# A change to a kernel

A Trainium2 kernel in raw Bass for eight cores. Each change is traced through the code before it is run; then its result is given, and at the end why.

## The inputs

The reference program's inputs, by name, type and shape, before any split over the cores:

~~~text
x: float32 [16, 128, 256]
ctx_2048: float32 [16, 128, 256]
mask_1x1x2048x2048_if1: int32 [1, 1, 256, 256]
mask_BxS2_bk0: bool [16, 128]
L0_attn_slope_rate: float32 [16, 1, 1]
L0_attn_w_qkv: float32 [6144, 256]
L0_attn_w_gate: float32 [2048, 256]
L0_attn_w_out: float32 [256, 2048]
L0_attn_norm_w: float32 [2048]
L0_xattn_wq: float32 [128, 128]
L0_xattn_bq: float32 [128]
L0_xattn_wk: float32 [128, 128]
L0_xattn_bk: float32 [128]
L0_xattn_wv: float32 [128, 128]
L0_xattn_bv: float32 [128]
L0_xattn_wo: float32 [128, 128]
L0_xattn_bo: float32 [128]
L0_ffn_gate_w: float32 [8, 256]
L0_ffn_shared_wg: float32 [352, 256]
L0_ffn_shared_wu: float32 [352, 256]
L0_ffn_shared_wd: float32 [256, 352]
L0_ffn_exp_wg: float32 [8, 176, 256]
L0_ffn_exp_wu: float32 [8, 176, 256]
L0_ffn_exp_wd: float32 [8, 256, 176]
L1_attn_Wq: float32 [256, 2048]
L1_attn_Wk: float32 [256, 1024]
L1_attn_Wv: float32 [256, 1024]
L1_attn_Wg: float32 [256, 8]
L1_attn_Wc: float32 [2048, 256]
L1_attn_bc: float32 [256]
L1_xattn_wq: float32 [256, 2048]
L1_xattn_wk: float32 [256, 512]
L1_xattn_wv: float32 [256, 512]
L1_xattn_wo: float32 [2048, 256]
L1_xattn_wk_ctx: float32 [256, 512]
L1_xattn_wv_ctx: float32 [256, 512]
L1_xattn_q_norm_w: float32 [128]
L1_xattn_k_norm_w: float32 [128]
L1_ffn_W_router: float32 [256, 8]
L1_ffn_W_gate: float32 [256, 688]
L1_ffn_W_up: float32 [256, 688]
L1_ffn_W_down: float32 [688, 256]
L1_ffn_sA_gate: float32 [256, 8]
L1_ffn_sB_gate: float32 [8, 688]
L1_ffn_sA_up: float32 [256, 8]
L1_ffn_sB_up: float32 [8, 688]
L1_ffn_sA_down: float32 [688, 8]
L1_ffn_sB_down: float32 [8, 256]
L1_ffn_A_gate: float32 [8, 256, 8]
L1_ffn_B_gate: float32 [8, 8, 688]
L1_ffn_A_up: float32 [8, 256, 8]
L1_ffn_B_up: float32 [8, 8, 688]
L1_ffn_A_down: float32 [8, 688, 8]
L1_ffn_B_down: float32 [8, 8, 256]
L1_ffn_expert_bias: float32 [8]
L2_attn_Wq: float32 [256, 32, 64]
L2_attn_bq: float32 [32, 64]
L2_attn_Wk: float32 [256, 8, 64]
L2_attn_bk: float32 [8, 64]
L2_attn_Wv: float32 [256, 8, 64]
L2_attn_bv: float32 [8, 64]
L2_attn_Wo: float32 [32, 64, 256]
L2_attn_bo: float32 [256]
L2_attn_sinks: float32 [32]
L2_ffn_A: float32 [8, 64, 256]
L2_ffn_Bw: float32 [8, 256, 64]
L2_ffn_Wg: float32 [8, 256]
L3_attn_Ws: float32 [256, 32]
L3_attn_Wa: float32 [256, 32]
L3_attn_Wo: float32 [256, 256]
L3_attn_bo: float32 [256]
L3_ffn_gate_w: float32 [16, 256]
L3_ffn_w1: float32 [16, 352, 256]
L3_ffn_w2: float32 [16, 256, 176]
L3_ffn_shared_w1: float32 [704, 256]
L3_ffn_shared_w2: float32 [256, 352]
~~~

## The kernel

This version passes the check below. Parts that the changes do not touch are left out, as marked.

~~~python
from contextlib import ExitStack
import concourse.bass as bass
import numpy as np
from concourse import mybir
F32 = mybir.dt.float32
F32R = mybir.dt.float32r
I32 = mybir.dt.int32
U8 = mybir.dt.uint8
ALU = mybir.AluOpType
ACT = mybir.ActivationFunctionType
AX = mybir.AxisListType.X
P = 128
B = 2
D = 256
KD = D // P
N = B * P
# ... lines 17 to 33 left out
class Core:
    def __init__(self, nc, ctx, dram):
# ... lines 36 to 41 left out
        self.bank = [ctx.enter_context(nc.psum_tensor(f"bank{i}", [P, 512], F32)) for i in range(8)]
        self.bank_n = [b[:, 0:N] for b in self.bank]
# ... lines 44 to 55 left out
        self.ident = self.constant("ident")
    def sb(self, name, shape, dt=F32, ctx=None):
        return (ctx or self.ctx).enter_context(self.nc.sbuf_tensor(name, shape, dt))
    def sem(self, name):
        self.sems_used += 1
        return self.shared_sems[self.sems_used - 1]
# ... lines 62 to 69 left out
    def weights(self, name):
        base = WEIGHT_BASE.get(name, 0)
        out = {}
        for part, lo, hi in WEIGHT_PARTS[name]:
            out[part] = self.arena[:, base + lo:base + hi]
        return out
    def load(self, eng, name):
# ... lines 77 to 79 left out
        if name == "L0a":
            first = width - HEAD_PAIRS * PAIR_SIZE + 6 * P
            pieces = [(self.first_loaded, first), (self.pair_loaded[0], PAIR_SIZE - 6 * P)]
            lo = 0
            for loaded, size in pieces + [(self.pair_loaded[r], PAIR_SIZE) for r in range(1, HEAD_PAIRS)]:
                eng.dma_start(self.arena[:, base + lo:base + lo + size], self.dram["w_L0a"][:, lo:lo + size]).then_inc(loaded, 16)
                lo += size
            return
        eng.dma_start(self.arena[:, base:base + width], self.dram[f"w_{name}"]).then_inc(self.weights_loaded[name], 16)
    def work(self, name):
        return self.carver(self.arena, *WORK[name])
    def exact_work(self):
        return self.carver(self.exact_parts, 0, EXACT_SIZE)
    def carver(self, area, lo, hi):
        taken = [lo]
        def carve(*shape):
            size = int(np.prod(shape))
            a = area[:, taken[0]:taken[0] + size]
            taken[0] += size
            assert taken[0] <= hi, (taken[0], hi)
            if len(shape) == 2:
                return a.rearrange("p (a b) -> p a b", a=shape[0])
            if len(shape) == 3:
# ... lines 103 to 114 stand in the diff
    return a.bitcast(F32R)
# ... lines 116 to 122 stand in the diff
        s["stats_done"], s["mv_done"], s["rstd_done"], s["xn_done"], s["turned"], s["features_done"])
    turned_bank = [core.bank[b][:, 0:D].rearrange("p (k t) -> p k t", k=KD) for b in range(B)]
    of_sequence = lambda a, b: a[:, :, b * P:(b + 1) * P]
    def vector(dve):
        nc.vector.memset(half, -0.5)
        dve.wait_ge(core.x_loaded, 16)
        nc.vector.bn_stats(stats[:, 0, :], core.x[:, 0, :]).then_inc(stats_done, 1)
        for b in range(B):
            dve.wait_ge(stats_done, b + 1)
            nc.vector.bn_aggr(mv[:, b, :], stats[:, b, :]).then_inc(mv_done, 1)
            if b + 1 < B:
                nc.vector.bn_stats(stats[:, b + 1, :], core.x[:, b + 1, :]).then_inc(stats_done, 1)
            dve.wait_ge(mv_done, b + 1)
            nc.vector.tensor_scalar(rstd[:, b:b + 1], mv[:, b, 1:2], LN_EPS, None, ALU.add).then_inc(s["eps_done"], 1)
        for b in range(B):
            dve.wait_ge(rstd_done, b + 1)
# ... lines 139 to 144 stand in the diff
                nc.vector.tensor_tensor(exact(of_sequence(s["xl"], b)), turned_bank[b], of_sequence(s["xh"], b),
                                        ALU.subtract).then_inc(features_done, 1)
    def gpsimd(pool):
        for b in range(B):
            pool.wait_ge(s["eps_done"], b + 1)
            nc.gpsimd.tensor_tensor(rstd[:, b:b + 1], rstd[:, b:b + 1], half[:, b:b + 1], ALU.pow).then_inc(rstd_done, 1)
    def tensor(pe):
        pe.wait_ge(core.const_loaded, 16)
        keep_clock(core)
        for b in range(B):
            pe.wait_ge(xn_done, b + 1)
            for k in range(KD):
                last = nc.tensor.transpose(turned_bank[b][:, k, :], xn[:, b, k * P:(k + 1) * P], core.ident)
            last.then_inc(turned, 1)
    def scalar(act):
        for b in range(B):
            act.wait_ge(turned, b + 1)
            if "xh" in s:
                nc.scalar.activation(exact(of_sequence(s["xh"], b)), turned_bank[b], ACT.Copy).then_inc(s["xh_done"], 1)
            else:
                nc.scalar.activation(core.xnT[:, :, b, :], turned_bank[b], ACT.Copy).then_inc(features_done, 1)
    return vector, gpsimd, tensor, scalar
def norm_state(core, name, carve, turn_to_features=True, exact_carve=None):
    names = ["stats_done", "mv_done", "eps_done", "rstd_done", "xn_done", "turned", "features_done"]
    s = {n: core.sem(f"{name}_{n}") for n in names + (["xh_done"] if exact_carve else [])}
# ... lines 170 to 177 left out
class SplitWeights:
    def __init__(self, core, name, weights, exact_carve):
        self.nc, self.weights, self.width = core.nc, weights, weights.shape[1] // KD
        self.high, self.low = exact_carve(KD * self.width), exact_carve(KD * self.width)
        self.high_done, self.done = core.sem(f"{name}_high_done"), core.sem(f"{name}_split_done")
    def split(self, dve):
        self.nc.vector.tensor_copy(exact(self.high), self.weights).then_inc(self.high_done, 1)
        dve.wait_ge(self.high_done, 1)
        self.nc.vector.tensor_tensor(exact(self.low), self.weights, self.high, ALU.subtract).then_inc(self.done, 1)
    def multiply(self, pe, out, s):
        pe.wait_ge(self.done, 1)
        columns = lambda part, k: exact(part[:, k * self.width:(k + 1) * self.width])
# ... lines 190 to 199 left out
                last = self.nc.tensor.matmul(out[:, b, :], exact(s["xl"])[:, k, b * P:(b + 1) * P], columns(self.high, k),
                                             start=False, stop=(k == KD - 1), skip_group_check=True)
        return last
def lightning_attention(core):
# ... lines 204 to 208 left out
    QKG, V = 3 * KD * P, KD * 2 * P
    AT = {"qkg0": (0, QKG), "v": (QKG, QKG + V), "qkg1": (QKG + V, 2 * QKG + V), "out": (2 * QKG + V, 2 * QKG + 2 * V)}
    SLOTS = 2
    block = core.sublayer()
    sem = lambda name: core.sem(f"L0a_{name}")
    carve, exact_carve = core.work("L0a"), core.exact_work()
    s = norm_state(core, "L0a", carve, exact_carve=exact_carve)
    xh, xl = exact(s["xh"]), exact(s["xl"])
    wh, wl = exact_carve(SLOTS, 2 * QKG + 2 * V), exact_carve(SLOTS, 2 * QKG + 2 * V)
# ... lines 218 to 223 left out
    q_bank, k_bank, _, g_bank, s_bank, o_bank = core.bank_n[0:6]
    v_bank, y_bank = core.bank[2][:, :], core.bank[6][:, :]
    def high(r, part):
        lo, hi = AT[part]
        return exact(wh[:, r % SLOTS, lo:hi])
    def low(r, part):
# ... lines 230 to 232 left out
    wh_done, wl_qkg_done, wl_vo_done = sem("wh_done"), sem("wl_qkg_done"), sem("wl_vo_done")
    q_made, k_made, v_made, g_made = sem("q_made"), sem("k_made"), sem("v_made"), sem("g_made")
# ... lines 235 to 238 left out
    ssq_made, msq_done, rms_done, y_made = sem("ssq_made"), sem("msq_done"), sem("rms_done"), sem("y_made")
    n_vector, n_gpsimd, n_tensor, n_scalar = normalise(core, s)
    over_tokens = lambda a: a.rearrange("p (b t) -> p b t", b=B)
    @block.gpsimd
    def _(pool):
        nc.gpsimd.memset(zeros, 0.0)
        n_gpsimd(pool)
        def rest(r, part):
            pool.wait_ge(wh_done, 4 * r + (2 if part == "v" else 4))
            lo, hi = AT[part]
            nc.gpsimd.tensor_tensor(low(r, part), pairs[:, r, lo:hi], wh[:, r % SLOTS, lo:hi],
                                    ALU.subtract).then_inc(wl_vo_done, 1)
# ... lines 251 to 284 left out
        for step in range(H + 2):
# ... lines 286 to 381 left out
        for step in range(H + 1):
# ... lines 383 to 415 left out
        def rest(h):
            lo, hi = AT[f"qkg{h % 2}"]
            dve.wait_ge(wh_done, 4 * (h // 2) + (1 if h % 2 == 0 else 3))
            nc.vector.tensor_tensor(low(h // 2, f"qkg{h % 2}"), pairs[:, h // 2, lo:hi], wh[:, h // 2 % SLOTS, lo:hi],
                                    ALU.subtract).then_inc(wl_qkg_done, 1)
# ... lines 421 to 449 left out
def channel_cross_attention(core):
# ... lines 451 to 453 left out
    SM, PT = 6, 12
# ... lines 455 to 458 left out
    SCALE = 1.0 / float(np.sqrt(np.float32(C)))
    w = core.weights("L0x")
    block = core.sublayer()
    sem = lambda name: core.sem(f"L0x_{name}")
    carve = core.work("L0x")
# ... lines 464 to 467 left out
    exact_carve = core.exact_work()
# ... lines 469 to 479 left out
    bank = core.bank
# ... lines 481 to 494 left out
    inverted, oT_done, y_made, y_added = sem("inverted"), sem("oT_done"), sem("y_made"), sem("y_added")
    n_vector, n_gpsimd, _, _ = normalise(core, s, tokens=q_all)
    both = lambda a: a.rearrange("p b d -> p (b d)")
# ... lines 498 to 522 left out
    def _(pe):
# ... lines 524 to 565 left out
        for step in range(made_at(SEQS - 1) + 6):
# ... lines 567 to 598 left out
            if step >= O_LAG and (step - O_LAG) % 2 == 0 and step <= made_at(SEQS - 1):
# ... lines 600 to 606 left out
                for kh in range(2):
                    for g in range(4):
                        left = v_one[:, m % 2, kh, 32 * g:32 * g + 32] if part == 0 else v_mask(n)
# ... lines 610 to 620 left out
    def _(act):
        act.wait_ge(core.weights_loaded["L0x"], 16)
        for i in range(B):
            act.wait_ge(proj_made, i + 1)
            bias = w["bk"] if i == 0 else w["bq"]
# ... lines 626 to 639 left out
        for step in range(UNITS + PT_LAG):
# ... lines 641 to 653 left out
            if step < UNITS:
# ... lines 655 to 658 left out
                for half in range(2):
                    last = nc.scalar.activation(probs[:, u % SM, half * D:(half + 1) * D],
                                                sm[:, u % SM, half * D:(half + 1) * D], ACT.Exp,
                                                bias=peak_neg[:, u % SM, half:half + 1], scale=-1.0)
                last.then_inc(exp_done, 1)
    @block.vector
    def _(dve):
# ... lines 666 to 687 left out
        for j in range(B // 2):
            dve.wait_ge(v_made, j + 1)
            nc.vector.tensor_tensor(v_all[:, 2 * j:2 * j + 2, :].rearrange("p b (h c) -> p (b h) c", h=2),
                                    t_bank[1][:, :].rearrange("p (a c) -> p a c", a=4), bv, ALU.add).then_inc(v_done, 1)
# ... lines 692 to 699 left out
        def add_to_x(i):
            dve.wait_ge(y_made, i + 1)
            xb = core.x[:, i, :]
            nc.vector.scalar_tensor_tensor(out=xb, in0=o_bank[i][:, 0:D], scalar=w["bo"], in1=xb,
                                           op0=ALU.add, op1=ALU.add).then_inc(y_added if i < SEQS - 1 else core.sublayer_done, 1)
        for step in range(made_at(SEQS - 1) + 8):
# ... lines 706 to 711 left out
            if 1 <= step <= UNITS:
                u = step - 1
                dve.wait_ge(masked, u + 1)
                for half in range(2):
                    part = sm[:, u % SM, half * D:(half + 1) * D]
                    last = nc.vector.tensor_tensor_reduce(out=part, in0=part, in1=fill[:, half * D:(half + 1) * D],
                                                          scale=1.0, scalar=3e38, op0=ALU.add, op1=ALU.min,
                                                          accum_out=peak_neg[:, u % SM, half:half + 1])
                last.then_inc(peak_done, 1)
            for i in range(SEQS):
                if step in (made_at(i) + 1, made_at(i) + 2):
                    invert_sums(i, step - made_at(i) - 1)
                if step == made_at(i) + 3:
                    normalise_heads(i)
                if step == made_at(i) + 7:
# ... lines 727 to 738 stand in the diff
        sem("logits_made"), sem("scored"), sem("route_step"), sem("share_done"), sem("share_turned"), sem("shareT_done"))
    logits = logits_bank[:, 0:B * E].rearrange("p (b e) -> p b e", b=B)
    gate_split = SplitWeights(core, name, gate, exact_carve)
    def logits_tensor(pe):
        gate_split.multiply(pe, logits, s).then_inc(logits_made, 1)
# ... lines 744 to 751 stand in the diff
            act.wait_ge(logits_made, 1)
            nc.scalar.activation(score, logits, ACT.Sigmoid).then_inc(scored, 1)
        else:
            act.wait_ge(step_done, 3)
# ... lines 756 to 762 stand in the diff
            done[0] += 1
# ... lines 764 to 810 stand in the diff
        step(nc.vector.tensor_copy(exact(share_parts[:, :, 0:R]), share))
        nc.vector.tensor_tensor(exact(share_parts[:, :, R:2 * R]), share, share_parts[:, :, 0:R],
                                ALU.subtract).then_inc(share_done, 1)
    return shareT, shareT_done, gate_split, (vector, logits_tensor, share_tensor, score_scalar, share_scalar)
# ... lines 815 to 845 stand in the diff
            core.load(sp, what)
# ... lines 847 to 890 stand in the diff
                out = y_bank[:, j * D:(j + 1) * D]
                nc.tensor.matmul(out, exact(hh[:, i % 2, tokens]), high, start=(i == 0 and j == 0), stop=False,
                                 skip_group_check=True)
# ... lines 894 to 905 stand in the diff
            if i == 0:
                act.wait_ge(core.weights_loaded[name], 16)
# ... lines 908 to 980 stand in the diff
    experts(core, "L0f", 8, 2, "sigmoid", 14, 11, scale=2.5, floor=1e-20)
def experts_2(core):
    experts(core, "L2f", 8, 1, "softmax", 4, 4, gated=False, scale=4.0)
def experts_3(core):
    experts(core, "L3f", 16, 6, "softmax", 25, 22)
LOADS = {"L0f": ["L1a"], "L1x": ["L1f"], "L1f": ["L2a"], "L2a": ["L2f", "L3a"], "L2x": ["L3f"], "L2f": [], "L3a": [],
         "L3x": ["L3sel"], "L3f": []}
def power_attention(core):
    nc, HQ, HK, OFFSET, EPS = core.nc, 16, 8, 6.906768, 1e-6
    SCALE = 1.0 / 128 ** 0.5
    w = core.weights("L1a")
# ... lines 992 to 995 left out
    C_SLOTS = 3
    block = core.sublayer()
    sem = lambda n: core.sem(f"L1a_{n}")
    carve, exact_carve = core.work("L1a"), core.exact_work()
    s = norm_state(core, "L1a", carve, exact_carve=exact_carve)
    xh, xl = exact(s["xh"]), exact(s["xl"])
# ... lines 1002 to 1011 left out
    on_bank, y_bank, v_bank = core.bank[4:6], (core.bank[2][:, :], core.bank[6][:, :]), core.bank[7][:, :]
# ... lines 1013 to 1015 left out
    causalT, ones = core.constant("causalT"), core.constant("ones")
    over_t = lambda m: m.unsqueeze(1).to_broadcast([P, B, P])
    by_token = lambda m: m.rearrange("p (j t) -> p j t", j=B)
    g_made, gate_step, exp0_done, soft_done, log_done, cum_made, cum_done = (
        sem("g_made"), sem("gate_step"), sem("exp0_done"), sem("soft_done"), sem("log_done"), sem("cum_made"), sem("cum_done"))
# ... lines 1021 to 1028 left out
    zh_done, zl_done, y_made, x_step = sem("zh_done"), sem("zl_done"), sem("y_made"), sem("x_step")
    n_vector, n_gpsimd, n_tensor, n_scalar = normalise(core, s)
# ... lines 1031 to 1051 left out
        for step in range(HQ + 2):
# ... lines 1053 to 1060 left out
    def _(pe):
# ... lines 1062 to 1074 left out
        for step in range(HQ + 4):
# ... lines 1076 to 1105 left out
            if step < HQ and step % 4 == 1:
# ... lines 1107 to 1111 left out
                high, low = (exact(part[:, r % 2, :]).rearrange("p (k n) -> p k n", k=KD) for part in (v_high, v_low))
                for j in range(B):
                    tokens, out = slice(j * P, (j + 1) * P), v_bank[:, j * N:(j + 1) * N]
# ... lines 1115 to 1170 left out
        nc.scalar.activation(soft, soft, ACT.Ln, bias=1.0).then_inc(soft_done, 1)
        round_v(0)
        for step in range(HQ + 2):
# ... lines 1174 to 1247 left out
        for step in range(HQ + 4):
# ... lines 1249 to 1303 left out
    sem = lambda n: core.sem(f"L1x_{n}")
    carve = core.work("L1x")
# ... lines 1306 to 1310 left out
    sums = carve(2, 24)
    qT, kT, v = carve(2, 16, P), carve(2, 4, 2 * P), carve(2, 2, 512)
    sm, probs, pT, oT = s["xn"].rearrange("p (a b) d -> p a (b d)", a=2), carve(2, 512), carve(2, 512), carve(2, 256)
    peak, peak_neg, total = carve(2, 2), carve(2, 2), carve(2, 2)
# ... lines 1315 to 1317 left out
    p_bank, x_bank, s_bank, t_bank, o_bank, y_bank = (
        core.bank[0:2], core.bank[2], core.bank[3], core.bank[4], core.bank[5], core.bank[6:8])
# ... lines 1320 to 1328 left out
    p_turned, pT_done, o_made, oT_done, y_made = (
        sem("p_turned"), sem("pT_done"), sem("o_made"), sem("oT_done"), sem("y_made"))
    n_vector, n_gpsimd, n_tensor, n_scalar = normalise(core, s)
# ... lines 1332 to 1340 left out
        for step in range(LEAD + NU):
# ... lines 1342 to 1378 left out
        for step in range(STEPS):
# ... lines 1380 to 1447 left out
        for step in range(LEAD + NU + LAG_O):
# ... lines 1449 to 1502 left out
        for step in range(LEAD + NU):
# ... lines 1504 to 1557 left out
def sink_attention(core):
# ... lines 1559 to 1571 left out
    SM = 3
    block = core.sublayer()
    sem = lambda n: core.sem(f"L2a_{n}")
    carve = core.work("L2a")
# ... lines 1576 to 1580 left out
    peak, sinks, sink_part, total = carve(2, 8), carve(32), carve(2, 8), carve(2, 8)
    p_bank, x_bank, s_bank, t_bank, o_bank, y_bank = (
        core.bank[0], core.bank[1], core.bank[2:4], core.bank[4:6], core.bank[6], core.bank[7])
# ... lines 1584 to 1590 left out
    p_turned, pT_done, o_made, oT_done, y_made, y_read, bias_added = (
        sem("p_turned"), sem("pT_done"), sem("o_made"), sem("oT_done"), sem("y_made"), sem("y_read"), sem("bias_added"))
    n_vector, n_gpsimd, n_tensor, n_scalar = normalise(core, s)
# ... lines 1594 to 1601 left out
        for step in range(STEPS):
# ... lines 1603 to 1620 left out
        for step in range(STEPS):
# ... lines 1622 to 1688 left out
        for step in range(STEPS):
# ... lines 1690 to 1713 left out
    def _(dve):
# ... lines 1715 to 1733 left out
        for step in range(STEPS):
            if step < NP:
# ... lines 1736 to 1739 left out
                else:
                    r = ROPES.index(n)
                    bias = w["bk"] if kind == "k" else w["bq"][:, 512 * int(kind[1]):512 * int(kind[1]) + 512]
# ... lines 1743 to 1777 left out
            if step == SLOT[3]:
                dve.wait_ge(s["xn_done"], B)
                nc.vector.tensor_tensor(core.x[:, :, :], core.x[:, :, :], w["bo"].unsqueeze(1).to_broadcast([P, B, D]), ALU.add).then_inc(bias_added, 1)
# ... lines 1781 to 1783 left out
def lora_experts(core):
    nc, CH, R = core.nc, 6, 72
    w = core.weights("L1f")
    IN, DOWN = 2 * KD * P, D + R
    W, SLOTS, ROUTES = IN + DOWN, 4, 9
    chunk_w = w["chunks"].rearrange("p (c f) -> p c f", c=CH)
    block = core.sublayer()
    sem = lambda n: core.sem(f"L1f_{n}")
    carve, exact_carve = core.work("L1f"), core.exact_work()
    s = norm_state(core, "L1f", carve, exact_carve=exact_carve)
    xh, xl = exact(s["xh"]), exact(s["xl"])
# ... lines 1795 to 1801 stand in the diff
    factor, low_gate, low_up, low_down = (carve(N)[0:R, :] for _ in range(4))
    silu, h = carve(2, N), carve(2, N)
    g_bank, u_bank, y_bank = core.bank_n[0:2], core.bank_n[2:4], core.bank[6]
    a_bank, b_bank, factor_bank = (core.bank_n[n][0:R, :] for n in (4, 5, 6))
    select_done, wh_done, wl_done, ah_done, al_done = (
        sem("select_done"), sem("wh_done"), sem("wl_done"), sem("ah_done"), sem("al_done"))
    low_made, factor_made, chunk_down, low_down_made = sem("low_made"), sem("factor_made"), sem("chunk_down"), sem("low_down_made")
    factor_done, low_done, low_down_done = sem("factor_done"), sem("low_done"), sem("low_down_done")
    g_made, u_made, silu_done, h_done = sem("g_made"), sem("u_made"), sem("silu_done"), sem("h_done")
    hh_done, hl_done, y_made = sem("hh_done"), sem("hl_done"), sem("y_made")
    n_vector, n_gpsimd, n_tensor, n_scalar = normalise(core, s)
    @block.sync
    def _(sp):
        for what in LOADS["L1f"]:
            core.load(sp, what)
    @block.gpsimd
    def _(pool):
        n_gpsimd(pool)
        def rest(c):
            pool.wait_ge(wh_done, c + 1)
            nc.gpsimd.tensor_tensor(exact(wl[:, c % SLOTS, :]), chunk_w[:, c, :], wh[:, c % SLOTS, :], ALU.subtract).then_inc(wl_done, 1)
        rest(0)
        pool.wait_ge(ah_done, 1)
        nc.gpsimd.tensor_tensor(exact(al), w["a_in"], ah, ALU.subtract).then_inc(al_done, 1)
# ... lines 1826 to 1828 left out
    def _(pe):
        def three_passes(bank, high, low, stop, width=P):
# ... lines 1831 to 1837 left out
        def wide(c):
            if c >= 2:
                pe.wait_ge(h_done, c - 1)
            pe.wait_ge(wl_done, c + 1)
# ... lines 1842 to 1844 left out
        def low_rank(c):
            columns = slice(c * P, (c + 1) * P)
            nc.tensor.matmul(g_bank[c % 2], w["b_gate"][0:R, columns], low_gate, start=False, stop=True).then_inc(g_made, 1)
            nc.tensor.matmul(u_bank[c % 2], w["b_up"][0:R, columns], low_up, start=False, stop=True).then_inc(u_made, 1)
        def down(c):
            pe.wait_ge(hh_done, c + 1)
            pe.wait_ge(hl_done, c + 1)
            high, low = exact(wh[:, c % SLOTS, IN:W]), exact(wl[:, c % SLOTS, IN:W])
            h_high, h_low = exact(hh[:, c % 2, :]), exact(hl[:, c % 2, :])
            nc.tensor.matmul(a_bank, high[:, D:DOWN], h_high, start=(c == 0), stop=False)
            nc.tensor.matmul(a_bank, low[:, D:DOWN], h_high, start=False, stop=False)
            last = nc.tensor.matmul(a_bank, high[:, D:DOWN], h_low, start=False, stop=(c == CH - 1))
            if c == CH - 1:
                last.then_inc(low_down_made, 1)
            for j in range(B):
                tokens, out = slice(j * P, (j + 1) * P), y_bank[:, j * D:(j + 1) * D]
                nc.tensor.matmul(out, h_high[:, tokens], high[:, 0:D], start=(c == 0 and j == 0), stop=False, skip_group_check=True)
                nc.tensor.matmul(out, h_high[:, tokens], low[:, 0:D], start=False, stop=False, skip_group_check=True)
                last = nc.tensor.matmul(out, h_low[:, tokens], high[:, 0:D], start=False, stop=False, skip_group_check=True)
            last.then_inc(chunk_down, 1)
        n_tensor(pe)
        logits_tensor(pe)
        wide(0)
        pe.wait_ge(al_done, 1)
        for bank, at in ((a_bank, 0), (b_bank, KD * R)):
            last = three_passes(bank, exact(ah[:, at:at + KD * R]), exact(al[:, at:at + KD * R]), stop=True, width=R)
        last.then_inc(low_made, 1)
        wide(1)
# ... lines 1873 to 1879 stand in the diff
                low_rank(c)
            if 1 <= c < CH - 1:
                wide(c + 1)
            if c >= 1:
                down(c - 1)
        pe.wait_ge(low_down_done, 1)
        for j in range(B):
            last = nc.tensor.matmul(y_bank[:, j * D:(j + 1) * D], low_down[:, j * P:(j + 1) * P],
                                    w["b_down"][0:R, :], start=False, stop=True, skip_group_check=True)
        last.then_inc(y_made, 1)
    @block.scalar
    def _(act):
        def round_chunk(c):
            if c >= SLOTS:
                act.wait_ge(chunk_down, c - SLOTS + 1)
            nc.scalar.activation(exact(wh[:, c % SLOTS, :]), chunk_w[:, c, :], ACT.Copy).then_inc(wh_done, 1)
        act.wait_ge(core.weights_loaded["L1f"], 16)
        round_chunk(0)
# ... lines 1898 to 1904 stand in the diff
        act.wait_ge(factor_made, 1)
        nc.scalar.copy(factor, factor_bank).then_inc(factor_done, 1)
        for c in range(CH + 1):
            if c < CH:
                act.wait_ge(g_made, c + 1)
                if c >= 2:
                    act.wait_ge(h_done, c - 1)
                nc.scalar.activation(silu[:, c % 2, :], g_bank[c % 2], ACT.Silu).then_inc(silu_done, 1)
            if c >= 1:
                act.wait_ge(h_done, c)
                if c >= 3:
                    act.wait_ge(chunk_down, c - 2)
                nc.scalar.activation(exact(hh[:, (c - 1) % 2, :]), h[:, (c - 1) % 2, :], ACT.Copy).then_inc(hh_done, 1)
# ... lines 1918 to 1920 left out
    def _(dve):
        dve.wait_ge(core.weights_loaded["L1f"], 16)
        gate_split.split(dve)
        n_vector(dve)
        for _ in r_vector(dve):
# ... lines 1926 to 1930 left out
        for c in range(CH + 1):
            if c < CH:
                dve.wait_ge(silu_done, c + 1)
                dve.wait_ge(u_made, c + 1)
                if c >= 2:
                    dve.wait_ge(hl_done, c - 1)
                nc.vector.tensor_tensor(h[:, c % 2, :], u_bank[c % 2], silu[:, c % 2, :], ALU.mult).then_inc(h_done, 1)
            if c >= 1:
                dve.wait_ge(hh_done, c)
# ... lines 1940 to 1947 left out
def token_attention(core, name):
    nc = core.nc
    own = name == "L3a"
    SCALE = 1.0 / float(np.sqrt(32)) if own else 1.0 / 16
    w = core.weights(name)
    block = core.sublayer()
    sem = lambda n: core.sem(f"{name}_{n}")
    carve = core.work(name)
    s = norm_state(core, name, carve)
    sm, pT = carve(B, P), carve(B, P)
    peak, total = carve(B), carve(B)
    s_bank, v_bank, t_bank, y_bank = core.bank[0:2], core.bank[2:4], core.bank[4:6], core.bank[6:8]
# ... lines 1960 to 1968 left out
    inverted, p_done, p_turned, pT_done, y_made, b_added = (
        sem("inverted"), sem("p_done"), sem("p_turned"), sem("pT_done"), sem("y_made"), sem("b_added"))
    n_vector, n_gpsimd, n_tensor, n_scalar = normalise(core, s)
# ... lines 1972 to 2079 left out
def column_cross_attention(core):
    nc = core.nc
    SCALE = 1.0 / 16
    block = core.sublayer()
    sem = lambda n: core.sem(f"L3x_{n}")
    carve = core.work("L3x")
# ... lines 2086 to 2088 left out
    peak, total = carve(B, 2), carve(B, 2)
    s_bank, y_bank = core.bank[2:4], core.bank[4:6]
    scores_made, peak_done, peak_negated, exp_done = sem("scores_made"), sem("peak_done"), sem("peak_negated"), sem("exp_done")
    inverted, p_done, y_made = sem("inverted"), sem("p_done"), sem("y_made")
    n_vector, n_gpsimd, _, _ = normalise(core, s, tokens=xn)
# ... lines 2094 to 2216 left out
def arrays_of(i):
    T = np.transpose
# ... lines 2219 to 2236 left out
    hidden = lambda e, sh, f: rows(wide(np.concatenate([T(e.reshape(-1, D)), T(sh)], 1), f)).reshape(P, KD, -1, P)
    down = lambda e, sh: rows(np.concatenate([e.transpose(0, 2, 1).reshape(-1, D), T(sh)], 0)).reshape(P, -1, D)
# ... lines 2239 to 2281 left out
    rank = lambda a, sh: np.concatenate([a.transpose(1, 0, 2).reshape(a.shape[1], -1), sh], 1)
# ... lines 2283 to 2301 left out
        core = Core(nc, ctx, dram)
# ... lines 2303 to 2310 left out
        for first, end in zip(PARTS, (*PARTS[1:], len(core.sublayers))):
# ... lines 2312 to 2345 left out
    shared = arrays_of(inputs)
# ... lines 2347 to 2356 left out
~~~

## The check

Each version is built for the chip and then run in the instruction-level simulator with its race detector on. The run must end, and the outputs must be finite and agree with the reference within bounds. A version can fail by a data race, a semaphore race, a deadlock, NaN or inf, wrong values, a read of memory that it has not written, or a refusal by the build. The simulator fills memory that was never written with NaN and refuses most reads of bytes that still belong to an earlier tile. The race detector takes semaphore waits and drains, with what follows from them, as order. Queue order serves between TensorE's matmuls and transposes, except in the row-tile case below; on another engine it does not order a compute instruction's write after an earlier compute instruction's read, whatever the distance. It also counts as data races, when nothing orders them, two engines on one PSUM bank and 32-partition quadrant, reads included; two matmuls from different row tiles of one tiling mode into one bank and quadrant; and two Pool instructions in which different Q7 cores both read or both write the same 16 partitions, the cores being counted from each operand's start partition. A wait on an engine's compute instruction covers its earlier compute instructions. Most reads of SBUF or PSUM bytes last written under another tensor's name are refused, padding included.

## Change 1, to the kernel above

~~~diff
--- before.py
+++ after.py
@@ -103,12 +103,12 @@
                 return a.rearrange("p (a b c) -> p a b c", a=shape[0], b=shape[1])
             return a
         return carve
-ARENA = 37212
+ARENA = 37167
 WORK = {"L0a": (0, 9000), "L0x": (0, 22300), "L0f": (0, 9000), "L1a": (0, 9000), "L1x": (0, 17250), "L1f": (24500, ARENA),
         "L2a": (17200, 33690), "L2x": (0, 4600), "L2f": (0, 4600), "L3a": (0, 4600), "L3x": (0, 4600), "L3f": (0, 4600)}
-WEIGHT_BASE = {"L0a": 9000, "L0x": 34521, "L0f": 22300, "L1a": 9000, "L1x": 24500, "L1f": 17250, "L2a": 3600,
+WEIGHT_BASE = {"L0a": 9000, "L0x": 34476, "L0f": 22300, "L1a": 9000, "L1x": 24500, "L1f": 17250, "L2a": 3600,
                "L2f": 33690, "L3a": 36270, "L3f": 4600, "L3sel": 24000}
-EXACT_SIZE = 12288
+EXACT_SIZE = 12352
 HEAD_PAIRS = 8
 PAIR_SIZE = 10 * D
 def exact(a):
@@ -116,7 +116,7 @@
 def keep_clock(core):
     for _ in range(WARM):
         core.nc.tensor.matmul(core.bank[1][:, D:D + P], core.ident, core.ident, start=True, stop=True)
-def normalise(core, s, tokens=None):
+def normalise(core, s, tokens=None, before_low=None):
     nc = core.nc
     mv, rstd, half, xn, stats = s["mv"], s["rstd"], s["half"], s["xn"], s["stats"]
     stats_done, mv_done, rstd_done, xn_done, turned, features_done = (
@@ -139,6 +139,8 @@
             out = xn[:, b, :] if tokens is None else tokens[:, b, :]
             nc.vector.tensor_scalar(out, core.x[:, b, :], mv[:, b, 0:1], rstd[:, b:b + 1],
                                     ALU.subtract, ALU.mult).then_inc(xn_done, 1)
+        if before_low is not None:
+            before_low(dve)
         if "xl" in s:
             for b in range(B):
                 dve.wait_ge(s["xh_done"], b + 1)
@@ -727,12 +729,13 @@
                     add_to_x(i)
 def router(core, name, E, top, kind, s, gate, carve, exact_carve, bias=None, scale=1.0, floor=0.0, ones=0):
     nc = core.nc
+    R, KEPT = E + ones, E + 8 - top
+    BLANK, TAKEN = -2e38, -3e38
     logits_bank, turn_bank = core.bank[7][:, 0:N], core.bank[7][:, N:2 * N]
-    R = E + ones
-    score, chosen_by, rank, total = carve(B, E), carve(B, E), carve(B, E), carve(B)
-    share = carve(B, R)
-    share_parts, shareT = exact_carve(B, 2 * R), exact_carve(N)
-    ahead = carve(B * E * (E + 1))
+    of_psum = lambda at, n: core.bank[7][:, at:at + B * n].rearrange("p (b n) -> p b n", b=B)
+    score, left, kept, share, sums = of_psum(32, E), of_psum(64, KEPT), of_psum(112, E), of_psum(144, R), core.bank[7][:, 178:178 + B]
+    listed, best, total = carve(B, KEPT), carve(B, 8), carve(B)
+    share_parts, shareT = exact_carve(B, P), exact_carve(N)
     assert kind == "sigmoid" or scale == 2.0 ** round(np.log2(scale))
     sem = lambda n: core.sem(f"{name}_{n}")
     logits_made, scored, step_done, share_done, share_turned, shareT_done = (
@@ -744,8 +747,7 @@
     def share_tensor(pe):
         pe.wait_ge(share_done, 1)
         for b in range(B):
-            last = nc.tensor.matmul(turn_bank[0:2 * R, b * P:(b + 1) * P], share_parts[:, b, :], core.ident,
-                                    start=True, stop=True)
+            last = nc.tensor.transpose(turn_bank[:, b * P:(b + 1) * P], share_parts[:, b, :], core.ident)
         last.then_inc(share_turned, 1)
     def score_scalar(act):
         if kind == "sigmoid":
@@ -756,7 +758,7 @@
             nc.scalar.activation(score, score, ACT.Exp).then_inc(scored, 1)
     def share_scalar(act):
         act.wait_ge(share_turned, 1)
-        nc.scalar.copy(exact(shareT[0:2 * R, :]), turn_bank[0:2 * R, :]).then_inc(shareT_done, 1)
+        nc.scalar.copy(exact(shareT[:, :]), turn_bank).then_inc(shareT_done, 1)
     def vector(dve):
         done = [0]
         def step(instruction):
@@ -764,47 +766,47 @@
             instruction.then_inc(step_done, 1)
             dve.wait_ge(step_done, done[0])
         each = lambda a: a.unsqueeze(2).to_broadcast([P, B, E])
-        step(nc.vector.memset(ahead, 0.0))
+        nc.vector.memset(listed[:, :, E:KEPT], BLANK)
+        step(nc.vector.memset(share_parts, 0.0))
         if kind == "softmax":
             dve.wait_ge(logits_made, 1)
             step(nc.vector.tensor_reduce(total, logits, AX, ALU.max))
             step(nc.vector.tensor_tensor(score, logits, each(total), ALU.subtract))
             dve.wait_ge(scored, 1)
-            step(nc.vector.tensor_reduce(total, score, AX, ALU.add))
-            step(nc.vector.reciprocal(total, total))
-            step(nc.vector.scalar_tensor_tensor(out=score, in0=score, scalar=scale, in1=each(total), op0=ALU.mult, op1=ALU.mult))
-        dve.wait_ge(scored, 1)
-        by = score
-        if bias is not None:
-            step(nc.vector.tensor_tensor(chosen_by, score, bias.unsqueeze(1).to_broadcast([P, B, E]), ALU.add))
-            by = chosen_by
+            step(nc.vector.tensor_reduce(sums, score, AX, ALU.add))
+            step(nc.vector.reciprocal(total, sums))
+            step(nc.vector.scalar_tensor_tensor(out=listed[:, :, 0:E], in0=score, scalar=scale, in1=each(total),
+                                                op0=ALU.mult, op1=ALU.mult))
+        else:
+            dve.wait_ge(scored, 1)
+            if bias is not None:
+                step(nc.vector.tensor_tensor(listed[:, :, 0:E], score, bias.unsqueeze(1).to_broadcast([P, B, E]), ALU.add))
+            else:
+                step(nc.vector.tensor_copy(listed[:, :, 0:E], score))
         yield
-        h = E // 2
-        while h:
-            lower, upper = (by.rearrange("p b (k n) -> p (b k) n", n=2 * h)[:, :, at:at + h] for at in (0, h))
-            blocks = ahead.rearrange("p (m r) -> p m r", r=2 * h * (E + 1))
-            against = lambda rows, columns: blocks[:, :, rows * E:(rows + h) * E].rearrange(
-                "p m (i f) -> p m i f", f=E)[:, :, :, columns:columns + h]
-            shape = [P, B * E // (2 * h), h, h]
-            along_rows = lambda v: v.unsqueeze(3).to_broadcast(shape)
-            along_columns = lambda v: v.unsqueeze(2).to_broadcast(shape)
-            nc.vector.tensor_tensor(against(h, 0), along_columns(lower), along_rows(upper), ALU.is_ge)
-            last = nc.vector.tensor_tensor(against(0, h), along_columns(upper), along_rows(lower), ALU.is_gt)
-            h //= 2
+        for b in range(B):
+            last = nc.vector.max(best[:, b, :], listed[:, b, 0:E])
         step(last)
-        step(nc.vector.tensor_reduce(rank, ahead.rearrange("p (b r) -> p b r", b=B)[:, :, 0:E * E].rearrange(
-            "p b (e f) -> p b e f", f=E), AX, ALU.add))
+        step(nc.vector.memset(best[:, :, top:8], BLANK))
+        for b in range(B):
+            last = nc.vector.match_replace(left[:, b, :], best[:, b, :], listed[:, b, :], TAKEN)
+        step(last)
         yield
         if kind == "sigmoid":
-            step(nc.vector.scalar_tensor_tensor(out=score, in0=rank, scalar=float(top), in1=score, op0=ALU.is_lt, op1=ALU.mult))
-            step(nc.vector.tensor_reduce(total, score, AX, ALU.add))
-            step(nc.vector.tensor_scalar(total, total, floor, None, ALU.add))
-            step(nc.vector.reciprocal(total, total))
-            last = nc.vector.scalar_tensor_tensor(out=share[:, :, 0:E], in0=score, scalar=scale, in1=each(total),
+            value = listed[:, :, 0:E]
+            if bias is not None:
+                value = carve(B, E)
+                step(nc.vector.tensor_copy(value, score))
+            step(nc.vector.scalar_tensor_tensor(out=kept, in0=left[:, :, 0:E], scalar=TAKEN, in1=value,
+                                                op0=ALU.is_equal, op1=ALU.mult))
+            step(nc.vector.tensor_reduce(sums, kept, AX, ALU.add))
+            step(nc.vector.tensor_scalar(sums, sums, floor, None, ALU.add))
+            step(nc.vector.reciprocal(total, sums))
+            last = nc.vector.scalar_tensor_tensor(out=share[:, :, 0:E], in0=kept, scalar=scale, in1=each(total),
                                                   op0=ALU.mult, op1=ALU.mult)
         else:
-            last = nc.vector.scalar_tensor_tensor(out=share[:, :, 0:E], in0=rank, scalar=float(top), in1=score,
-                                                  op0=ALU.is_lt, op1=ALU.mult)
+            last = nc.vector.scalar_tensor_tensor(out=share[:, :, 0:E], in0=left[:, :, 0:E], scalar=TAKEN,
+                                                  in1=listed[:, :, 0:E], op0=ALU.is_equal, op1=ALU.mult)
         if ones:
             last = nc.vector.memset(share[:, :, E:R], scale)
         step(last)
@@ -815,31 +817,39 @@
 def experts(core, name, E, top, kind, chunks, routed, gated=True, **how):
     nc = core.nc
     w = core.weights(name)
-    PARTS_IN = 2 * KD if gated else KD
-    IN = PARTS_IN * P
+    GATES = 2 if gated else 1
+    IN = GATES * KD * P
     W = IN + D
     chunk_w = w["chunks"].rearrange("p (c f) -> p c f", c=chunks)
-    select_loaded = (w["select"] if "select" in w else core.weights("L3sel")["select"])[0:2 * E, :]
+    select_loaded = w["select"] if "select" in w else core.weights("L3sel")["select"]
     order = list(range(routed, chunks)) + list(range(routed))
     shared = chunks - routed
     SLOTS, LOW_SLOTS, LAG = 5, 4, 2
+    DEEP = 2 if gated else 4
+    assert shared or chunks <= DEEP
     block = core.sublayer()
     sem = lambda n: core.sem(f"{name}_{n}")
     carve, exact_carve = core.work(name), core.exact_work()
     s = norm_state(core, name, carve, exact_carve=exact_carve)
     xh, xl = exact(s["xh"]), exact(s["xl"])
     wh, wl = exact_carve(SLOTS, W), exact_carve(LOW_SLOTS, W)
-    select = exact(exact_carve(routed * P)[0:2 * E, :])
-    first, partly, h = (carve(2, N) for _ in range(3))
+    select = exact(exact_carve(routed * P))
+    first, partly = carve(DEEP, N), carve(2, N)
     hh, hl = exact_carve(2, N), exact_carve(2, N)
     shareT, shareT_done, gate_split, (r_vector, logits_tensor, share_tensor, score_scalar, share_scalar) = router(
         core, name, E, top, kind, s, w["router"], carve, exact_carve, **how)
-    g_bank, u_bank, c_bank, y_bank = core.bank_n[0:2], core.bank_n[2:4], core.bank_n[4:6], core.bank[6]
-    wh_done, wl_in_done, wl_down_done, select_done = sem("wh_done"), sem("wl_in_done"), sem("wl_down_done"), sem("select_done")
+    g_bank, u_bank, c_bank, y_bank = core.bank_n[0:DEEP], core.bank_n[2:4], core.bank_n[4:6], core.bank[6]
+    h = c_bank
+    wh_done, wl_done, select_done = sem("wh_done"), sem("wl_done"), sem("select_done")
     g_made, u_made, c_made, down_made = sem("g_made"), sem("u_made"), sem("c_made"), sem("down_made")
     first_done, partly_done, h_done = sem("first_done"), sem("partly_done"), sem("h_done")
     hh_done, hl_done, y_made = sem("hh_done"), sem("hl_done"), sem("y_made")
-    n_vector, n_gpsimd, n_tensor, n_scalar = normalise(core, s)
+    n_vector, n_gpsimd, n_tensor, n_scalar = normalise(core, s, before_low=gate_split.split)
+    def first_read(eng, i):
+        if not gated or i < shared:
+            eng.wait_ge(h_done, i + 1)
+        else:
+            eng.wait_ge(partly_done, i - shared + 1)
     @block.sync
     def _(sp):
         for what in LOADS[name]:
@@ -847,44 +857,56 @@
     @block.gpsimd
     def _(pool):
         n_gpsimd(pool)
+        pool.wait_ge(s["xn_done"], B)
         for i, c in enumerate(order):
             pool.wait_ge(wh_done, i + 1)
             if i >= LOW_SLOTS:
                 pool.wait_ge(down_made, i - LOW_SLOTS + 1)
-            nc.gpsimd.tensor_tensor(exact(wl[:, i % LOW_SLOTS, 0:IN]), chunk_w[:, c, 0:IN], wh[:, i % SLOTS, 0:IN],
-                                    ALU.subtract).then_inc(wl_in_done, 1)
+            nc.gpsimd.tensor_tensor(exact(wl[:, i % LOW_SLOTS, :]), chunk_w[:, c, :], wh[:, i % SLOTS, :],
+                                    ALU.subtract).then_inc(wl_done, 1)
     @block.tensor
     def _(pe):
         n_tensor(pe)
-        pe.wait_ge(s["features_done"], B)
         logits_tensor(pe)
-        def hidden(i, c):
-            if i >= 2:
-                pe.wait_ge(h_done, i - 1)
+        def hidden(i):
             high = exact(wh[:, i % SLOTS, 0:IN]).rearrange("p (j m) -> p j m", m=P)
             low = exact(wl[:, i % LOW_SLOTS, 0:IN]).rearrange("p (j m) -> p j m", m=P)
+            banks = (g_bank[i % DEEP], u_bank[i % 2])
+            def high_passes(n):
+                if n == 0 and i >= DEEP:
+                    pe.wait_ge(first_done, i - DEEP + 1)
+                if n == 1 and i >= 2:
+                    first_read(pe, i - 2)
+                for k in range(KD):
+                    nc.tensor.matmul(banks[n], high[:, n * KD + k, :], xh[:, k, :], start=(k == 0), stop=False)
+                    nc.tensor.matmul(banks[n], high[:, n * KD + k, :], xl[:, k, :], start=False, stop=False)
+            def low_passes(n):
+                pe.wait_ge(wl_done, i + 1)
+                for k in range(KD):
+                    last = nc.tensor.matmul(banks[n], low[:, n * KD + k, :], xh[:, k, :], start=False, stop=(k == KD - 1))
+                last.then_inc((g_made, u_made)[n], 1)
             pe.wait_ge(wh_done, i + 1)
-            for j in range(PARTS_IN):
-                bank = (g_bank, u_bank)[j // KD][i % 2]
-                nc.tensor.matmul(bank, high[:, j, :], xh[:, j % KD, :], start=(j % KD == 0), stop=False)
-                nc.tensor.matmul(bank, high[:, j, :], xl[:, j % KD, :], start=False, stop=False)
-            pe.wait_ge(wl_in_done, i + 1)
-            for j in range(PARTS_IN):
-                bank = (g_bank, u_bank)[j // KD][i % 2]
-                last = nc.tensor.matmul(bank, low[:, j, :], xh[:, j % KD, :], start=False, stop=(j % KD == KD - 1))
-                if j % KD == KD - 1:
-                    last.then_inc((g_made, u_made)[j // KD], 1)
-            if c < routed:
-                if c == 0:
-                    share_tensor(pe)
-                    pe.wait_ge(shareT_done, 1)
-                    pe.wait_ge(select_done, 1)
-                nc.tensor.matmul(c_bank[i % 2], select[:, c * P:(c + 1) * P], exact(shareT[0:2 * E, :]),
-                                 start=True, stop=True).then_inc(c_made, 1)
+            high_passes(0)
+            if i > 0:
+                low_passes(0)
+            if gated:
+                high_passes(1)
+            if i == 0:
+                low_passes(0)
+            if gated:
+                low_passes(1)
+        def choose(i):
+            c = order[i]
+            if c == 0:
+                pe.wait_ge(shareT_done, 1)
+                pe.wait_ge(select_done, 1)
+            if i >= 2:
+                pe.wait_ge(hl_done, i - 1)
+            nc.tensor.matmul(c_bank[i % 2], select[:, c * P:(c + 1) * P], exact(shareT[:, :]),
+                             start=True, stop=True).then_inc(c_made, 1)
         def down(i):
             pe.wait_ge(hh_done, i + 1)
             pe.wait_ge(hl_done, i + 1)
-            pe.wait_ge(wl_down_done, i + 1)
             high, low = exact(wh[:, i % SLOTS, IN:W]), exact(wl[:, i % LOW_SLOTS, IN:W])
             for j in range(B):
                 tokens = slice(j * P, (j + 1) * P)
@@ -894,12 +916,29 @@
                 nc.tensor.matmul(out, exact(hh[:, i % 2, tokens]), low, start=False, stop=False, skip_group_check=True)
                 last = nc.tensor.matmul(out, exact(hl[:, i % 2, tokens]), high, start=False, stop=(i == chunks - 1),
                                         skip_group_check=True)
-            last.then_inc(down_made if i < chunks - 1 else y_made, 1)
-        for step in range(chunks + LAG):
-            if step < chunks:
-                hidden(step, order[step])
-            if step >= LAG:
-                down(step - LAG)
+                if i == chunks - 1:
+                    last.then_inc(y_made, 1)
+            if i < chunks - 1:
+                last.then_inc(down_made, 1)
+        if shared:
+            for step in range(chunks + LAG):
+                if step == shared:
+                    share_tensor(pe)
+                if step < chunks:
+                    hidden(step)
+                    if step >= shared:
+                        choose(step)
+                if step >= LAG:
+                    down(step - LAG)
+        else:
+            for i in range(chunks):
+                hidden(i)
+            share_tensor(pe)
+            for step in range(chunks + 1):
+                if step < chunks:
+                    choose(step)
+                if step >= 1:
+                    down(step - 1)
     @block.scalar
     def _(act):
         def split(i):
@@ -908,73 +947,85 @@
             if i >= SLOTS:
                 act.wait_ge(down_made, i - SLOTS + 1)
             nc.scalar.activation(exact(wh[:, i % SLOTS, :]), chunk_w[:, order[i], :], ACT.Copy).then_inc(wh_done, 1)
+        def take_first(i):
+            act.wait_ge(g_made, i + 1)
+            if i >= DEEP:
+                first_read(act, i - DEEP)
+            nc.scalar.activation(first[:, i % DEEP, :], g_bank[i % DEEP], ACT.Silu if gated else ACT.Copy).then_inc(first_done, 1)
+        def round_h(i):
+            act.wait_ge(h_done, i + 1)
+            if i >= 2:
+                act.wait_ge(down_made, i - 1)
+            nc.scalar.activation(exact(hh[:, i % 2, :]), h[i % 2], ACT.Copy).then_inc(hh_done, 1)
         split(0)
         if "select" not in w:
             act.wait_ge(core.weights_loaded["L3sel"], 16)
         nc.scalar.activation(select, select_loaded, ACT.Copy).then_inc(select_done, 1)
         n_scalar(act)
+        split(1)
         score_scalar(act)
-        split(1)
-        for step in range(chunks + 1):
-            if step == shared:
-                share_scalar(act)
-            if step < chunks:
-                act.wait_ge(g_made, step + 1)
-                if step >= 2:
-                    act.wait_ge(h_done, step - 1)
-                nc.scalar.activation(first[:, step % 2, :], g_bank[step % 2],
-                                     ACT.Silu if gated else ACT.Copy).then_inc(first_done, 1)
-            if step + 2 < chunks:
-                split(step + 2)
-            if step >= 1:
-                i = step - 1
-                act.wait_ge(h_done, i + 1)
+        if shared:
+            for step in range(chunks + 1):
+                if step >= 1:
+                    round_h(step - 1)
+                if step == shared:
+                    share_scalar(act)
+                if step < chunks:
+                    take_first(step)
+                if step + 2 < chunks:
+                    split(step + 2)
+        else:
+            for i in range(chunks):
                 if i >= 2:
-                    act.wait_ge(down_made, i - 1)
-                nc.scalar.activation(exact(hh[:, i % 2, :]), h[:, i % 2, :], ACT.Copy).then_inc(hh_done, 1)
+                    split(i)
+                take_first(i)
+            share_scalar(act)
+            for i in range(chunks):
+                round_h(i)
     @block.vector
     def _(dve):
         dve.wait_ge(core.weights_loaded[name], 16)
-        gate_split.split(dve)
         n_vector(dve)
-        def hidden(i, c):
-            dve.wait_ge(first_done, i + 1)
+        def hidden(i):
+            c = order[i]
             if i >= 2:
                 dve.wait_ge(hl_done, i - 1)
-            source = first
+            dve.wait_ge(first_done, i + 1)
             if gated:
                 dve.wait_ge(u_made, i + 1)
-                out = partly if c < routed else h
-                last = nc.vector.tensor_tensor(out[:, i % 2, :], u_bank[i % 2], first[:, i % 2, :], ALU.mult)
-                source = partly
-            if c < routed:
-                dve.wait_ge(c_made, c + 1)
-                if gated:
-                    last.then_inc(partly_done, 1)
-                    dve.wait_ge(partly_done, c + 1)
-                last = nc.vector.tensor_tensor(h[:, i % 2, :], c_bank[i % 2], source[:, i % 2, :], ALU.mult)
-            last.then_inc(h_done, 1)
-        def rests(i):
-            dve.wait_ge(wh_done, i + 1)
-            if i >= LOW_SLOTS:
-                dve.wait_ge(down_made, i - LOW_SLOTS + 1)
-            nc.vector.tensor_tensor(exact(wl[:, i % LOW_SLOTS, IN:W]), chunk_w[:, order[i], IN:W], wh[:, i % SLOTS, IN:W],
-                                    ALU.subtract).then_inc(wl_down_done, 1)
+            if c >= routed:
+                nc.vector.tensor_tensor(h[i % 2], u_bank[i % 2], first[:, i % 2, :], ALU.mult).then_inc(h_done, 1)
+                return
+            source = first[:, i % DEEP, :]
+            if gated:
+                source = partly[:, i % 2, :]
+                nc.vector.tensor_tensor(source, u_bank[i % 2], first[:, i % 2, :], ALU.mult).then_inc(partly_done, 1)
+                dve.wait_ge(partly_done, c + 1)
+            dve.wait_ge(c_made, c + 1)
+            nc.vector.tensor_tensor(h[i % 2], c_bank[i % 2], source, ALU.mult).then_inc(h_done, 1)
+        def rest(i):
             dve.wait_ge(hh_done, i + 1)
-            nc.vector.tensor_tensor(exact(hl[:, i % 2, :]), h[:, i % 2, :], hh[:, i % 2, :], ALU.subtract).then_inc(hl_done, 1)
+            if i >= 2:
+                dve.wait_ge(down_made, i - 1)
+            nc.vector.tensor_tensor(exact(hl[:, i % 2, :]), h[i % 2], hh[:, i % 2, :], ALU.subtract).then_inc(hl_done, 1)
         routing = r_vector(dve)
-        for i, c in enumerate(order):
+        if not shared:
+            for _ in routing:
+                pass
+        for i in range(chunks):
             if i < shared:
                 next(routing, None)
-            elif i == shared:
+            if shared and i >= 1:
+                rest(i - 1)
+            if i == shared:
                 for _ in routing:
                     pass
-            hidden(i, c)
-            if i >= 1:
-                rests(i - 1)
-        rests(chunks - 1)
-        dve.wait_ge(y_made, 1)
+            hidden(i)
+            if not shared and i >= 1:
+                rest(i - 1)
+        rest(chunks - 1)
         for j in range(B):
+            dve.wait_ge(y_made, j + 1)
             last = nc.vector.tensor_tensor(core.x[:, j, :], y_bank[:, j * D:(j + 1) * D], core.x[:, j, :], ALU.add)
         last.then_inc(core.sublayer_done, 1)
 def experts_0(core):
@@ -1795,7 +1846,7 @@
     wh, wl = exact_carve(SLOTS, W), exact_carve(SLOTS, W)
     ah, al = exact_carve(2 * KD * R), exact_carve(2 * KD * R)
     hh, hl = exact_carve(2, N), exact_carve(2, N)
-    select = exact(exact_carve(R)[0:2 * ROUTES, :])
+    select = exact(exact_carve(R))
     shareT, shareT_done, gate_split, (r_vector, logits_tensor, share_tensor, score_scalar, share_scalar) = router(
         core, "L1f", 8, 2, "sigmoid", s, w["router"], carve, exact_carve, bias=w["bias"], scale=0.125,
         floor=1e-8, ones=1)
@@ -1873,7 +1924,7 @@
         share_tensor(pe)
         pe.wait_ge(select_done, 1)
         pe.wait_ge(shareT_done, 1)
-        nc.tensor.matmul(factor_bank, select, exact(shareT[0:2 * ROUTES, :]), start=True, stop=True).then_inc(factor_made, 1)
+        nc.tensor.matmul(factor_bank, select, exact(shareT[:, :]), start=True, stop=True).then_inc(factor_made, 1)
         pe.wait_ge(low_done, 1)
         for c in range(CH + 1):
             if c < CH:
@@ -1898,7 +1949,7 @@
         nc.scalar.activation(exact(ah), w["a_in"], ACT.Copy).then_inc(ah_done, 1)
         n_scalar(act)
         score_scalar(act)
-        nc.scalar.activation(select, w["select"][0:2 * ROUTES, :], ACT.Copy).then_inc(select_done, 1)
+        nc.scalar.activation(select, w["select"], ACT.Copy).then_inc(select_done, 1)
         for c in range(1, SLOTS):
             round_chunk(c)
         share_scalar(act)
~~~

### Trace

1. Hunks in diff order.
- ARENA goes 37212 → 37167, the L0x weight base 34521 → 34476, and EXACT_SIZE 12288 → 12352.
- `normalise` gains `before_low`, called after `xn_done` and before the `xl` loop.
- `router`: `score`, `left`, `kept`, `share` and `sums` move into bank 7. The rank matrix gives way to `max` and `match_replace`. `share_parts` becomes (B, 128), and a transpose replaces the identity matmul.
- `experts`: `select` takes all 128 rows. `h` becomes `c_bank` (banks 4, 5). `DEEP` slots serve `first` and `g_bank`. One `wl_done` replaces two semaphores.
- The PE, ACT and DVE loops are reordered, the `features_done` wait on PE goes, and `y_made` is incremented and waited per `j`.
- `lora_experts`: 128-row `select` and `shareT`.

2. Space. For L3f, `exact_carve` takes 1024 for `xh` and `xl` if they are KD·N each, 5·768 + 4·768 = 6912 for `wh`/`wl`, 22·128 = 2816 for `select`, 1024 for `hh`/`hl`, 256 + 256 for the router and 2·32 = 64 for the gate. The sum is 12352, exactly EXACT_SIZE. L0f weights from 22300 are 14·768 + 16 + 1408 = 12176, ending at 34476, the new L0x base. The net SBUF change is −45 + 64 floats, or 76 bytes per partition. The full total cannot be formed, and the width of L3a's weights at 36270 is in unprinted lines.

3. Bank 7 columns. Logits take 0 to 2E ≤ 32 and `score` 32 to 64. For L3f, KEPT = 16 + 8 − 6 = 18, so `left` is 64 to 100; for L2f it is 64 to 94. `kept` is 112 to 144, `share` 144 to 176 at most, `sums` 178 to 180, and `turn_bank` 256 to 512. Nothing overlaps. Do engines collide there? PE writes logits, then `logits_made`; ACT writes `score`, then `scored`; DVE works until `share_done`, and only then does `share_tensor` write. For softmax, ACT waits `step_done` 3: the share_parts memset, the reduce, the subtraction. The waits chain the three engines.

4. Operands. Each DVE instruction has at most one PSUM tensor input: `in0=left` with `in1=value`, `share` with `share_parts`, `u_bank` with `first`, `h` with `hh`. The PSUM page states that VectorE may take only one, and that PSUM writes need 4-byte dtypes; all these are fp32. `listed[:, :, E:KEPT]` has 8 − top blanks and `best[:, :, top:8]` has 8 − top BLANK entries, so `match_replace` marks exactly the top entries plus the blanks. `share_parts` is zeroed before use, so rows past 2R of `shareT` are zero. The upper rows of `select` come with the all-partition weight load, but the host fill is not printed.

5. Removed `features_done` wait. Does PE read `xl` or overwrite bank 0 too early? `logits_tensor` runs `multiply`, whose printed matmul reads `xl`. In `lora_experts` the calls are `n_tensor(pe)`, `logits_tensor(pe)` with no printed wait between, and there `split` precedes `n_vector`, so `self.done` says nothing about `xl`. A wait inside lines 190 to 199 would serve both callers, but those lines are left out. This stays unproved either way from the print.

6. `h` in banks 4 and 5, L0f (shared = 3, chunks = 14). DVE writes h(0) into bank 4 and increments `h_done`. ACT reads after `act.wait_ge(h_done, i + 1)`; DVE reads again after `hh_done`. hidden(2) writes bank 4 after `hl_done` ≥ 1. choose(3) writes bank 5 after `hl_done` ≥ 2, which is rest(1). A middle trip, i = 8: `hl_done` ≥ 7 covers rest(6), the last reader of bank 4. Closed by `pe.wait_ge(hl_done, i - 1)`.

7. `g`/`u` banks and SBUF slots. hidden(2) on PE waits `first_done` ≥ 1 for bank 0, then `first_read(pe, 0)`: `h_done` ≥ 1 for bank 2. hidden(5) waits `first_read(pe, 3)`: `partly_done` ≥ 1, and chunk 3 is c = 0. ACT's `first` slot reuse waits the same events. `partly` reuse on DVE follows `hl_done` ≥ i − 1, which comes after the reading multiply. `wl` slot 0 at i = 4 waits `down_made` ≥ 1.

8. Deadlock? PE step 3 needs `share_done`, produced by DVE in trip 2 before rest(1). choose(3) needs `shareT_done`, which ACT gives after round_h(2); that needs `h_done` 3 and `down_made` 1. down(0) ran at PE step 2. DVE's rest(2) needs `hh_done` 3 from the same round_h(2). hidden(3) then gets `c_made` 1. In a middle trip, choose(8) needs rest(6), from round_h(6), which needs `down_made` 5, given by down(4) at step 6. The last, round_h(13), needs `down_made` 12, given by down(11) at step 13. For L2f, choose(2) needs rest(0), which DVE reaches after hidden(1). No cycle appears.

9. The tail. In `down(13)` the loop over `j` now holds `if i == chunks - 1: last.then_inc(y_made, 1)`. So `y_made` becomes 1 when the j = 0 matmuls end. PE then issues the j = 1 matmuls, `out = y_bank[:, 256:512]`, with no wait between. On DVE, `dve.wait_ge(y_made, j + 1)` with j = 0 passes at 1, and `tensor_tensor(core.x[:, 0, :], y_bank[:, 0:256], ...)` reads.

10. Do these share a bank? `y_bank = core.bank[6]`, one [128, 512] fp32 tensor of 2 KiB per partition: exactly one bank. Columns 0 to 255 and 256 to 511 are both in bank 6, over all four quadrants. The PSUM page of the Trainium skill says that a TensorE write and a VectorE access to the same bank and quadrant collide even at disjoint columns, and that guarding must go by bank. Does anything order the j = 0 read against the j = 1 matmuls? PE waits nothing after its first `y_made` increment, and DVE waits only for 1. The old code waited once, after an increment issued behind both halves. The read is therefore unordered with at least three PE writes to bank 6, in L0f already.

11. Remaining places. The second read, j = 1, waits 2 and is clean. `lora_experts` keeps its single `y_made` after both `j`. `gate_split.split` as `before_low` runs after `weights_loaded` on DVE. The added Pool wait on `xn_done` only delays.

12. Weighing. Deadlock, index ranges and router values close as traced; the hidden wait in `multiply` and the host rows of `select` are open but not shown faulty. The bank 6 overlap follows from printed lines on every schedule, as an unordered pair, and is first met at the end of `experts_0`. The forecast is a data race through a PSUM bank conflict.

Verdict before the run: it fails with a data race (chance of passing: 4 in 100).

### Result

The version failed with a data race.

~~~text
PsumBankConflict: PSUM bank conflict (core 0): DVE READ(bank6) and the earlier PE WRITE(bank6) both use PSUM bank 6, partitions 0-31, and nothing orders them: the earlier instruction is PE instruction #1193 and engine DVE is only synchronized with PE instructions through #1190.
Prior Instruction I-1936 :  PE Matmult out=[dt.float32@bank6_set+256:[[512, 128], [1, 256]]] in=[dt.float32r@exact_parts_set+3840:[[12352, 128], [1, 256]], dt.float32r@exact_parts_set+10240:[[12352, 128], [1, 128]]] start_tensor_calc=False stop_tensor_calc=True tile_size=(128, 128) tile_position=(0, 0)  update:S[shared103]++1
Current Instruction I-3233 : DVE TensorTensor wait:S[shared103]>=1 out=[dt.float32@x_tokens_set:[[512, 128], [1, 256]]] in=[dt.float32@bank6_set:[[512, 128], [1, 256]], dt.float32@x_tokens_set:[[512, 128], [1, 256]]] op=AluOpType.add 
~~~

## Trying a fix

Steps 9 and 10 found this fault. At the end of L0f, DVE I-3233 waits `shared103` (`y_made`) >= 1 and reads bank 6 from column 0; that covers PE #1190, while #1193 (I-1936), the last j = 1 matmul at bank6+256, stays unordered. DVE must wait for both increments.

~~~diff
--- before.py
+++ after.py
@@ -1025,6 +1025,6 @@
                 rest(i - 1)
         rest(chunks - 1)
+        dve.wait_ge(y_made, B)
         for j in range(B):
-            dve.wait_ge(y_made, j + 1)
             last = nc.vector.tensor_tensor(core.x[:, j, :], y_bank[:, j * D:(j + 1) * D], core.x[:, j, :], ALU.add)
         last.then_inc(core.sublayer_done, 1)
~~~

PE raises `y_made` once per `j` in the last `down`, so the count ends at B = 2, and reaching it covers all matmuls into bank 6. Both DVE reads follow. No later PE step waits on those reads, so no cycle arises, and no space changes. All three `experts` calls share the line. The remaining risk is a second fault hidden in L1f, L2f or L3f, such as in the softmax path or the 128-row `select`. Chance of passing: 86 in 100.

The patched version passed the check.

The run confirms that waiting for B on `y_made` cures the race; the patched version was not run on a chip. It gives up the early read, and no wait uses the first increment alone. The forecast's "No later PE step waits on those reads" holds only within the sublayer: later `xn_done` waits on PE follow them. No cycle arises, since both increments precede the reads. No other printed place needs mending.

## Why change 1 failed

The deciding rule is in the PSUM page of the Trainium skill: two engines on one bank and quadrant conflict even at disjoint columns. Before the change, one increment behind both `j` and one wait before both reads kept them apart.

That page measures TensorE-write against VectorE-read collisions on trn2 (error 1004, wrong reads), so a chip would be harmed when the accesses overlap.

The trace in hindsight. Step 10 decided it, resting on step 9, and both hold.

Step 5 rested on left-out lines of `multiply`. The patched version also lacks the `features_done` wait in `experts` and passed, so that doubt closes for the simulator. The unformed space total of step 2 and the unprinted `select` rows of step 4 close the same way, since the repair leaves both alone. The trace named no second fault, and the run showed none.

To carry over. When one completion increment is split per half so that a reader can start early, check whether the halves share a PSUM bank and quadrant: neither VectorE nor ScalarE may read or write one half while TensorE still writes the other, even at disjoint columns.
